# A change to a kernel

A Trainium2 kernel in raw Bass. Each change is traced through the code before it is run; then its result is given, and at the end why.

## The inputs

From the reference program:

~~~python
kernel_name = 'mk_recurrent_d1_jaxref_r4_3ddf59'
~~~

The reference program's inputs, by name, type and shape:

~~~text
L0_attn_hidden_states: float32 [4, 1024, 256]
L0_attn_attn_norm_w: float32 [256]
L0_attn_Wq: float32 [256, 1024]
L0_attn_Wk: float32 [256, 1024]
L0_attn_Wv: float32 [256, 1024]
L0_attn_Wo: float32 [1024, 256]
L0_attn_attn_out_norm_w: float32 [128]
L0_attn_mlp_norm_w: float32 [256]
L0_attn_Wgate: float32 [256, 1024]
L0_attn_Wup: float32 [256, 1024]
L0_attn_Wdown: float32 [1024, 256]
L0_ffn_w_gate: float32 [704, 256]
L0_ffn_w_up: float32 [704, 256]
L0_ffn_w_down: float32 [256, 704]
~~~

## The kernel

This version passes the check below. Parts that the changes do not touch are left out, as marked.

~~~python
from contextlib import ExitStack
import concourse.bass as bass
from concourse import mybir
ALU = mybir.AluOpType
ACT = mybir.ActivationFunctionType
AX_X = mybir.AxisListType.X
F32 = mybir.dt.float32
F32R = mybir.dt.float32r
U32 = mybir.dt.uint32
I32 = mybir.dt.int32
P = 128
BANK = 512
QUAD = 32
QUADS = P // QUAD
EPS = 1e-5
# ... lines 16 to 30 left out
    def cut(self, *shape):
        n = 1
        for d in shape:
            n *= d
        piece = self.tensor[:, self.at:self.at + n]
        self.at += n
        assert self.at <= self.width, (self.at, self.width)
        if len(shape) == 1:
            return piece
        names = "abcd"[:len(shape)]
        return piece.rearrange(f"p ({' '.join(names)}) -> p {' '.join(names)}",
                               **dict(zip(names, shape)))
def build(nc, x, attn_w, Wq, Wk, Wv, Wo, out_w, mlp_w, Wgate, Wup, Wdown, w_gate, w_up, w_down, out):
    batches, tokens, D = x.shape
    HD = Wq.shape[1]
    H = HD // P
    KD = D // P
# ... lines 48 to 54 left out
    CH = BANK // P
    TB = CH * P
    HALVES = tokens // TB
    BLOCKS = batches * HALVES
    STEPS = HALVES * H
# ... lines 60 to 66 left out
    x_blocks = x.rearrange("b (s c p) d -> (b s) p c d", p=P, c=CH)
# ... lines 68 to 70 left out
    kept_xq, kept_h2 = (nc.dram_tensor(name, (BLOCKS, QUADS, P, KD * CH * QUAD), F32).ap()
                        for name in ("kept_xq", "kept_h2"))
    kept_h4 = nc.dram_tensor("kept_h4", (2, QUADS, P, T4 * QUAD), F32).ap()
    PIECE_OF = ((1, 0), (1, 1), (0, 0), (0, 1), (2, 0), (2, 1))
    PIECE4 = (N4, N4, N4, N4, T4 // 2 * D, T4 // 2 * D)
    kept_w4 = [nc.dram_tensor(f"kept_w4_{m}", (P, PIECE4[m]), F32).ap() for m in range(len(PIECE_OF))]
    ctx = ExitStack()
    with ctx:
        def sb(name, shape, dt):
            return ctx.enter_context(nc.sbuf_tensor(name, shape, dt))
        def sem(name):
            return ctx.enter_context(nc.semaphore(name))
# ... lines 83 to 105 left out
        ident = sb("ident", [P, P], F32)
        causal = sb("causal", [P, 1, P], F32)
        nw_attn = sb("nw_attn", [P, KD], F32)
        nw_mlp = sb("nw_mlp", [P, KD], F32)
        nw_out = sb("nw_out", [P, 1], F32)
        eps = sb("eps", [P, 1], F32)
        warm = sb("warm", [P, 1], F32)
        WORK = 17500
        work = sb("work", [P, WORK], F32)
        one = Arena(work, WORK)
        x_in = one.cut(CH, D)
        v_sb = one.cut(2, CH, BANK)
        xn = one.cut(2, CH, D)
# ... lines 119 to 124 stand in the diff
        attn = one.cut(CH, P)
        oT = one.cut(CH, P)
        squares = one.cut(CH, P)
        squares16 = squares.rearrange("p c n -> p (c n)").bitcast(mybir.dt.bfloat16)\
            .rearrange("p (c d) -> p c d", c=CH)
        x2 = one.cut(CH, ROW)
        x2_end = one.at
        state = one.cut(CH - 1, P)
        carry = one.cut(H, P)
        assert one.at - not_yet >= 2 * WCOLS
        v_at = CH * D
        raw_w = [work[:, at:at + WCOLS].rearrange("p (k n) -> p k n", k=KD)
                 for at in (v_at, v_at + WCOLS, not_yet)]
# ... lines 138 to 144 stand in the diff
        down4_at = one.at
        w4_tile = one.cut(max(PIECE4))
        w4_scale = one.cut(3, max(PIECE4) // FP4_GROUP)
        grid_x = x_in.rearrange("p c d -> p (c d)")
        h_flat = h_sb.rearrange("p c d -> p (c d)")
        assert one.at - down4_at >= N4P and max(PIECE4) <= CH * D
        leaving = one.cut(QUADS, 2, CH * QUAD)
# ... lines 152 to 171 left out
        raw_gate4 = two.cut(KD, N4)
# ... lines 173 to 177 left out
        xq_in = two.cut(CH * D)
# ... lines 179 to 200 left out
        ps = ctx.enter_context(nc.psum_tensor("ps", [P, 8, BANK], F32))
        s_const = sem("s_const")
        def split_product(pe, out_ap, weight, activation, kinds, first, last, skip=False):
            for n, (wp, ap) in enumerate(PRODUCTS):
# ... lines 205 to 210 left out
        B_Q, B_K, B_V, B_SCORE, B_STATE, B_O, B_Y = 0, 1, 2, 3, 4, 5, 6
        B_TURN = B_V
# ... lines 213 to 219 stand in the diff
        w_parts = [(1, 0, FIRST), (0, 0, FIRST), (2, 0, BANK), (1, FIRST, HD), (0, FIRST, HD), (2, BANK, HD), (3, 0, D)]
        W_OUT = 6
        projections = ((Wq, wq), (Wk, wk), (Wv, wv), (Wo, wo))
        w_loaded = [sem(f"weight_part{i}_loaded") for i in range(len(w_parts))]
        w_hi, w_ready = sem("weight_hi_done"), sem("weight_ready")
        gu_loaded, gu_hi, gu_ready = sem("wgate_up_loaded"), sem("wgate_up_hi"), sem("wgate_up_ready")
# ... lines 226 to 234 stand in the diff
        k_done, k_ready = sem("k_done"), sem("k_ready")
        v_done, v_ready = sem("v_done"), sem("v_ready")
# ... lines 237 to 241 left out
        o_done, o_sq_ready, o_root_ready = sem("o_done"), sem("o_sq_ready"), sem("o_root_ready")
# ... lines 243 to 245 left out
        y_done, x2_summed, x2_sq_ready = sem("y_done"), sem("x2_summed"), sem("x2_sq_ready")
# ... lines 247 to 249 left out
        def updates(j):
            return CH if j < H else CH - 1
# ... lines 252 to 258 stand in the diff
        TMP, YY = 10, 11
        NEWTON = 4
        QUANTIZE = 9
        PIECES = len(PIECE_OF)
        B_GATE, B_UP, B_MLP, B_GATE4, B_UP4, B_TURN4, B_OUT4 = 0, 1, 2, 4, 5, 6, 7
        wdown_loaded, wdown_hi, wdown_ready = sem("wdown_loaded"), sem("wdown_hi"), sem("wdown_ready")
        w4_loaded, down4_loaded = sem("w_gate4_loaded"), sem("w_down4_loaded")
        w4_hi, w4_ready = sem("w4_hi"), sem("w4_ready")
        xq_loaded, h2_loaded, xb_loaded = sem("xq_loaded"), sem("h2_loaded"), sem("xb_loaded")
# ... lines 268 to 296 left out
                return ((B_GATE, B_SCORE), (B_GATE4, B_UP4))[e]
            return B_GATE4, UP4_BANKS[e]
# ... lines 299 to 313 stand in the diff
                    if not again:
                        sp.wait_ge(leaving_clear, 1)
# ... lines 316 to 319 left out
                    if o is not None:
                        sp.wait_ge(o_norm_ready, o)
                    sp.dma_start(moved.rearrange("b p x -> p b x"), leaving.rearrange("p b i x -> p b (i x)"))\
# ... lines 323 to 331 left out
                def attention_transfers(b, j, first, final):
                    t0, n0 = b * STEPS, b * HALVES
# ... lines 334 to 338 left out
                    if h == 0:
                        sp.wait_ge(gu_ready, n + 1)
                        if n:
                            sp.wait_ge(xq_stored, 16 * n)
                        else:
                            sp.wait_ge(h_turned, KD)
# ... lines 345 to 350 left out
                    if h == CH and 3 <= n <= PIECES:
                        sp.wait_ge(piece_ready, n)
                        sp.dma_start(kept_w4[n - 1], h_flat[:, 0:PIECE4[n - 1]]).then_inc(piece_stored, 16)
                    if h == (CH if n == BLOCKS - 1 else H - 1):
                        if n + 2 < BLOCKS:
                            sp.wait_ge(x_rounded, n + 1)
# ... lines 357 to 362 stand in the diff
                          .then_inc(h2_stored, 16)
                    if h in (CH + 1, CH + 2) and n < PIECES:
# ... lines 365 to 378 stand in the diff
                        sp.dma_start(raw_down4[0], kept_w4[4]).then_inc(down4_loaded, 16)
                        sp.wait_ge(h2_turned, BLOCKS)
                        sp.dma_start(raw_down4[1], kept_w4[5]).then_inc(down4_loaded, 16)
# ... lines 382 to 398 left out
                def load_turned(to, quads, done_sem):
                    for q in range(QUADS):
                        sp.dma_start(in_quads(to)[q * QUAD:(q + 1) * QUAD],
                                     quads[q].rearrange("(b p) x -> p b x", b=QUADS)).then_inc(done_sem, 16)
# ... lines 403 to 412 left out
                sp.wait_ge(o_done, batches * STEPS)
# ... lines 414 to 433 left out
                for n in range(BLOCKS):
                    exchange4(n * CH)
                    if n == 0:
                        sp.wait_ge(wdown_ready, 2)
                        sp.dma_start(xb, x_blocks[0]).then_inc(xb_loaded, 16)
                    if n == 2:
                        sp.wait_ge(h2_turned, BLOCKS + 1)
                        sp.dma_start(kept_h2[BLOCKS - 1].rearrange("a p x -> p a x"),
                                     leaving.rearrange("p a i x -> p a (i x)")).then_inc(h2_stored, 16)
# ... lines 443 to 445 left out
                    else:
                        sp.wait_ge(res_ready, n)
                        sp.dma_start(out_blocks[n - 1], res).then_inc(out_stored, 16)
                        sp.dma_start(xb, x_blocks[n]).then_inc(xb_loaded, 16)
# ... lines 450 to 472 left out
            def _(pool):
                pool.memset(ident[:, :], 0.0).then_inc(s_const, 1)
                pool.memset(causal[:, :, :], 1.0).then_inc(s_const, 1)
                pool.memset(eps[:, :], EPS).then_inc(s_const, 1)
                pool.memset(leaving[:, :, 1, :], 0.0).then_inc(leaving_clear, 1)
                pool.wait_ge(s_const, 3)
                pool.affine_select(out=ident[:, :], in_=ident[:, :], compare_op=ALU.not_equal, fill=1.0,
                                   base=0, pattern=[[-1, P]], channel_multiplier=1).then_inc(s_const, 1)
                pool.affine_select(out=causal[:, :, :], in_=causal[:, :, :], compare_op=ALU.is_ge, fill=0.0,
                                   base=0, pattern=[[0, 1], [1, P]], channel_multiplier=-1).then_inc(s_const, 1)
# ... lines 483 to 485 left out
                pool.memset(x2, 0.0).then_inc(x2_summed, 1)
                pool.sem_inc(product_ready, 1)
                for n in range(BLOCKS - 1):
                    pool.wait_ge(sum_read, n + 2)
                    for c in range(CH):
                        pool.wait_ge(g4_ready, n * CH + c + 2)
                        pool.tensor_tensor(res[:, c, :], res[:, c, :], g4[:, c, :], ALU.mult).then_inc(product_ready, 1)
# ... lines 493 to 498 left out
            def _(pe):
                def turn_h(k):
# ... lines 501 to 503 left out
                    done.then_inc(h_turned, 1)
                def project(w, bank, h, parity, done_sem):
# ... lines 506 to 528 left out
                    if h == H - 1:
                        done.then_inc(y_done, 1)
                pe.wait_ge(leaving_clear, 1)
# ... lines 532 to 548 stand in the diff
                    for wp in (HI, LO):
                        pe.matmul(ps[:, B_K, :], wk[:, wp, k, 0:P], hT[:, 0, HI, k, :], start=k == 0 and wp == HI,
                                  stop=False)
# ... lines 552 to 563 left out
                def gate_up4(n, c, halves=(0, 1), networks=(0, 1)):
                    for e in halves:
# ... lines 566 to 568 left out
                        for w, bank, done_sem in [both[i] for i in networks]:
# ... lines 570 to 574 left out
                            elif n == 0 and c == 0:
                                if e:
                                    pe.wait_ge(o_norm_ready, batches * STEPS)
                            elif n == 0 and c == 1:
                                pe.wait_ge(h4_ready, 2)
                                pe.wait_ge(x2_summed, BLOCKS + 1)
# ... lines 581 to 588 left out
                def score_and_project(b, j, final):
                    t0, n0 = b * STEPS, b * HALVES
# ... lines 591 to 593 left out
                    ahead = not (final and s == HALVES - 1)
# ... lines 595 to 600 left out
                    if h == CH and ahead:
                        pe.wait_ge(hT_ready, (n0 + s) * KD + 2 * KD)
# ... lines 603 to 613 left out
                    pe.wait_ge(v_ready, min(CH, STEPS - j) + t0 + j if final else t0 + j + CH)
                    if ahead or h < CH:
                        values(*((1, h, s) if h < CH else (0, h - CH, 1 - s)))
                def attend(b, j, first, final):
                    t0, n0 = b * STEPS, b * HALVES
                    h, s = j % H, j // H
                    ahead = not (final and s == HALVES - 1)
# ... lines 621 to 623 left out
                        pe.wait_ge(state_ready, b * UPDATES + updates_before(j))
                    for c in range(updates(j)):
                        done = pe.matmul(ps[:, B_STATE, c * P:(c + 1) * P], k_tok[:, c, :],
                                         v_sb[:, half, c, hv:hv + P], start=True, stop=True)
                    done.then_inc(ds_done, 1)
                    if h == CH - 1 and ahead:
                        pe.wait_ge(h_ready, n0 + s + 2)
                        pe.wait_ge(k_perm_ready, t0 + j + 2)
                        turn_h(0)
                        pe.wait_ge(attn_ready, t0 + j + 1)
                        turn_h(1)
                    pe.wait_ge(attn_ready, t0 + j + 1)
                    if not first or j:
                        pe.wait_ge(o_norm_ready, t0 + j)
                    for c in range(CH):
                        pe.matmul(ps[:, B_O, c * P:(c + 1) * P], attn[:, c, :], v_sb[:, half, c, hv:hv + P],
                                  start=c == 0, stop=s == 0 and c == 0, skip_group_check=True)
                    for c in range(0 if s else 1, CH):
                        before = carry[:, h, :] if c == 0 else state[:, c - 1, :]
# ... lines 643 to 646 left out
                    done.then_inc(o_done, 1)
                    if not first or j >= LAG:
                        if (j - LAG) % H == 0:
                            pe.wait_ge(w_ready, len(w_parts))
                            pe.wait_ge(x2_summed, n0 + s + 1)
# ... lines 652 to 737 left out
                pe.wait_ge(attn_ready, batches * STEPS)
# ... lines 739 to 770 left out
            @block.scalar
            def _(act):
# ... lines 773 to 779 stand in the diff
                    done.then_inc(h_ready, 1)
                def turned_hi(k, parity, value, banks=H_BANKS):
                    act.wait_ge(h_turned, value)
                    act.activation(hT[:, parity, HI, k, :], ps[:, banks[k], :], ACT.Copy,
# ... lines 784 to 790 stand in the diff
                def copy_k(value):
                    act.wait_ge(k_done, value)
                    act.activation(kT, ps[:, B_K, :], ACT.Copy).then_inc(k_ready, 1)
                def permute_k():
                    act.activation(k_perm,
                                   ps[:, B_K, :].rearrange("p (c b t) -> p c b t", b=QUADS, t=QUAD), ACT.Copy)\
                       .then_inc(k_perm_ready, 1)
                def copy_v(value, half, c, bank=B_V):
                    act.wait_ge(v_done, value)
                    act.activation(v_sb[:, half, c, :], ps[:, bank, :], ACT.Copy).then_inc(v_ready, 1)
                def o_hi(value):
                    act.wait_ge(oT_ready, value)
                    act.activation(onT[:, HI, :], oT.rearrange("p c n -> p (c n)"), ACT.Copy).then_inc(onT_hi, 1)
                def last_o_hi(value):
                    act.wait_ge(o_turned, value)
                    act.activation(onT[:, HI, :], ps[:, B_TURN, :], ACT.Copy).then_inc(onT_hi, 1)
                def o_root(value):
                    act.wait_ge(o_done, value)
# ... lines 809 to 817 left out
                def first_state(value, before):
# ... lines 819 to 821 left out
                    act.wait_ge(state_ready, before)
                    act.activation(state[:, 0, :], ps[:, B_STATE, 0:P], ACT.Copy).then_inc(state_ready, 1)
                def x2_squares(value):
                    act.wait_ge(x2_summed, value)
# ... lines 826 to 833 left out
                def normed_h2(value, to):
                    act.wait_ge(x2_ready, value)
                    if value <= BLOCKS:
                        act.wait_ge(xn_ready, min(value + 1, BLOCKS))
                        if value == BLOCKS:
                            act.wait_ge(x_rounded, BLOCKS)
                    else:
                        act.wait_ge(w4_ready, PIECES)
# ... lines 842 to 844 left out
                def xT_hi_of(n, turns):
                    for r in turns:
                        to, loaded, src, read = (xqT, xq_loaded, xq_in, (up4_done, n * 2 * CH)) if r < KD else \
                                                (h2T, h2_loaded, h2_in, (up_done, n * FT))
                        k = r % KD
                        if k == 0:
                            act.wait_ge(loaded, 16 * QUADS * (n + 1))
                            if n:
                                act.wait_ge(*read)
                            elif r == 0:
                                act.wait_ge(k_done, batches * STEPS)
                        act.activation(as_tokens(to[:, HI, k, :]), landed(src, k), ACT.Copy)\
                           .then_inc(xT_hi, 1)
                def weights4_hi(m, turned_piece):
# ... lines 859 to 862 left out
                    act.activation(to, turned_piece, ACT.Copy).then_inc(w4_hi, 1)
                def weight_hi(i):
                    n, c0, c1 = w_parts[i]
                    act.wait_ge(w_loaded[i], 16)
                    scale = nw_out[:, 0:1] if n == 3 else 1.0
                    act.activation(projections[n][1][:, HI, :, c0:c1], raw_w[n][:, :, c0:c1], ACT.Copy, scale=scale)\
                       .then_inc(w_hi, 1)
                def wgate_up_hi(b, s):
                    act.wait_ge(gu_loaded, 32 * (b * HALVES + s) + 32)
# ... lines 872 to 894 stand in the diff
                for i in range(4, len(w_parts)):
                    weight_hi(i)
# ... lines 897 to 900 left out
                def attention(b, j, first, final):
                    t0, n0 = b * STEPS, b * HALVES
                    h, s = j % H, j // H
                    last = j == STEPS - 1
                    ahead = not (final and s == HALVES - 1)
                    if final and last:
                        act.wait_ge(k_turned, 1)
                        act.wait_ge(ds_done, t0 + j)
                        act.activation(k_tok, chunks(ps[:, B_K, :]), ACT.Copy).then_inc(k_tok_ready, 1)
# ... lines 910 to 934 left out
                    if final and j == STEPS - LAG:
                        act.wait_ge(w4_loaded, 16 * KD)
                        act.wait_ge(k_tok_ready, t0 + j + 1)
                        act.wait_ge(oT_ready, t0 + j - 1)
                        for k in range(KD):
                            weights4_hi(2 + k, raw_gate4[:, k, :])
                        xT_hi_of(0, range(KD))
                    if final and last:
                        act.wait_ge(down4_loaded, 32)
                        act.wait_ge(q_done, batches * STEPS)
                        for k in range(2):
# ... lines 946 to 953 stand in the diff
                    attention(0, j, True, False)
                for b in range(batches - 1):
                    for j in range(ROLL, STEPS):
# ... lines 957 to 959 left out
                for j in range(ROLL, STEPS):
# ... lines 961 to 968 left out
                def hmT_hi(n, f):
                    act.wait_ge(hm_ready, n * FT + f + 1)
                    act.activation(hmT[:, f % 2, HI, :], hm, ACT.Copy).then_inc(hm_hi, 1)
# ... lines 972 to 992 left out
                act.sem_inc(g4_ready, 1)
# ... lines 994 to 997 left out
                def wdown_hi_of(i):
# ... lines 999 to 1001 left out
                    act.activation(wdown[:, HI, part, :], raw_wdown[:, part, :], ACT.Copy).then_inc(wdown_hi, 1)
# ... lines 1003 to 1042 left out
            def _(dve):
                def settled(ins, mine):
                    ins.then_inc(dve1, 1)
                    dve.wait_ge(dve1, mine.next())
                def inverse_root(arg, rt, to, mine, arg_ready=None):
                    y, u = small[:, YY, :], small[:, TMP, :]
                    settled(dve.reciprocal(y, small[:, rt, :]), mine)
                    settled(dve.tensor_tensor(u, y, y, ALU.mult), mine)
                    if arg_ready is not None:
# ... lines 1052 to 1087 stand in the diff
                                             hT[:, parity, HI, k, :].bitcast(F32), ALU.mult, ALU.subtract)\
                       .then_inc(hT_ready, 1)
                def o_lo(value):
                    dve.wait_ge(onT_hi, value)
                    dve.tensor_tensor(onT[:, LO, :], oT.rearrange("p c n -> p (c n)"), onT[:, HI, :].bitcast(F32),
                                      ALU.subtract).then_inc(onT_ready, 1)
                def last_o_lo(value):
                    dve.wait_ge(onT_hi, value)
                    dve.tensor_tensor(onT[:, LO, :], ps[:, B_TURN, :], onT[:, HI, :].bitcast(F32), ALU.subtract)\
                       .then_inc(onT_ready, 1)
                def residual(parity, value):
                    dve.wait_ge(y_done, value)
                    dve.wait_ge(x2_stored, value * 16)
                    dve.tensor_tensor(x2[:, :, 0:D], ps[:, B_Y:B_Y + 2, :].rearrange("p a (c d) -> p (a c) d", d=D),
                                      xn[:, parity, :, :], ALU.add).then_inc(x2_summed, 1)
                def x2_factor(value, mine):
# ... lines 1104 to 1106 left out
                    dve.sem_inc(x2_ready, 1)
# ... lines 1108 to 1117 left out
                def wgate_up_lo(b, s):
                    dve.wait_ge(gu_hi, b * HALVES + s + 1)
                    hi, lo = (r_gate_up[:, part, :, s, b * PIECE:(b + 1) * PIECE] for part in (HI, LO))
                    dve.scalar_tensor_tensor(lo, gu_piece, nw_mlp[:, s:s + 1], hi.bitcast(F32),
                                             ALU.mult, ALU.subtract).then_inc(gu_ready, 1)
# ... lines 1123 to 1135 left out
                def fp4_grid(data, g, mine):
                    settled(dve.tensor_scalar(g.bitcast(U32), data.bitcast(U32), EXPONENT, None, ALU.bitwise_and), mine)
                    settled(dve.tensor_scalar(g, g, 1.0, 1.5 * 2.0 ** 22, ALU.max, ALU.mult), mine)
                def fp4_add(data, g, mine, op=ALU.add):
                    settled(dve.tensor_tensor(data, data, g, op), mine)
                def fp4_scaled(data, scale):
                    return dve.tensor_tensor(groups_of(data), groups_of(data), wide(scale[:, 1, :]), ALU.mult)
                def turn_blocks(to, data, done_sem):
                    for k in range(KD):
# ... lines 1145 to 1162 stand in the diff
                def early_extras(b, j, mine):
                    h, s = j % H, j // H
                    n = b * HALVES + s
                    ahead, rounds_piece, final = n < BLOCKS - 1, 1 <= n <= PIECES, n == BLOCKS - 1
                    x_of_block = xn[:, s, :, :].rearrange("p c d -> p (c d)")
                    if rounds_piece:
                        piece, scale, grid_w = w4_of(n - 1)
                    if h == 0 and rounds_piece:
# ... lines 1171 to 1177 stand in the diff
                        x2_factor(n + 1, mine)
                    if h == 3 and rounds_piece:
                        fp4_add(piece, grid_w, mine, ALU.subtract)
# ... lines 1181 to 1185 left out
                    if h == CH + 1:
# ... lines 1187 to 1189 left out
                        elif rounds_piece:
                            dve.wait_ge(piece_stored, 16 * (n - KD))
# ... lines 1192 to 1206 left out
                def late_extras(b, j, mine):
                    h, s = j % H, j // H
                    n = b * HALVES + s
                    ahead, rounds_piece, final = n < BLOCKS - 1, 1 <= n <= PIECES, n == BLOCKS - 1
                    x_of_block = xn[:, s, :, :].rearrange("p c d -> p (c d)")
# ... lines 1212 to 1218 stand in the diff
                        fp4_scales(x_of_block, xq_new, x_scale, mine)
                    if h == 1:
                        wgate_up_lo(b, s)
                    if h == 1 and rounds_piece:
# ... lines 1223 to 1229 stand in the diff
                    if h == CH - 1 and rounds_piece:
                        settled(fp4_scaled(piece, scale), mine)
# ... lines 1232 to 1242 left out
                    if h == CH + 1 and final:
                        dve.wait_ge(xq_stored, 16 * n + 16)
# ... lines 1245 to 1249 left out
                    if h == CH + 3 and n < PIECES:
                        piece, scale, grid_w = w4_of(n)
# ... lines 1252 to 1254 left out
                def weights4_lo(m, turned_piece):
# ... lines 1256 to 1260 left out
                    if m < PIECES - 1:
                        dve.tensor_tensor(lo, turned_piece, hi.bitcast(F32), ALU.subtract).then_inc(w4_ready, 1)
# ... lines 1263 to 1267 left out
                    dve.tensor_scalar(lo[high, last, :].rearrange("p (o n) -> p o n", n=P),
                                      ident[high, :].rearrange("p (o n) -> p o n", o=1)
                                      .to_broadcast([P - REST4, D // P, P]), 0.0, None, ALU.mult)
                    dve.tensor_tensor(hi[high, last, :], turned_piece[high, last, :], hi[high, last, :].bitcast(F32),
                                      ALU.subtract).then_inc(w4_ready, 1)
                def turn_o():
                    dve.transpose(oT.rearrange("p c (a d) -> p c a d", a=QUADS), o_landed).then_inc(oT_ready, 1)
# ... lines 1275 to 1281 stand in the diff
                    n = n0 + s
                    ahead = not (final and s == HALVES - 1)
# ... lines 1284 to 1286 left out
                    if not (final and j == STEPS - 1):
# ... lines 1288 to 1300 left out
                    for c in range(updates(j)):
                        to = state[:, c, :] if c < CH - 1 else carry[:, h, :]
                        share = ps[:, B_STATE, c * P:(c + 1) * P]
                        if last is not None:
                            if c:
                                dve.wait_ge(state_ready, b * UPDATES + updates_before(j) + c)
                            dve.tensor_tensor(to, share, last, ALU.add).then_inc(state_ready, 1)
# ... lines 1308 to 1316 left out
                    if final and j >= PLAIN:
# ... lines 1318 to 1321 left out
                        dve.tensor_tensor(o_plain, ps[:, B_O, :].rearrange("p (c n) -> p c n", c=CH),
                                          factor.rearrange("p (c n) -> p c n", n=1).to_broadcast([P, CH, P]),
                                          ALU.mult).then_inc(o_norm_ready, 1)
                    else:
                        dve.wait_ge(moved_out, 16 * (t0 + j + 2))
                        dve.tensor_tensor(o_perm, ps[:, B_O, :].rearrange("p (c a d) -> p c a d", c=CH, a=QUADS),
                                          factor.rearrange("p (c a d) -> p c a d", a=1, d=1)
                                          .to_broadcast([P, CH, QUADS, QUAD]), ALU.mult).then_inc(o_norm_ready, 1)
# ... lines 1330 to 1361 left out
                def quantize_add(data):
                    dve.tensor_tensor(data, data, grid4, ALU.add).then_inc(dve2, 1)
# ... lines 1364 to 1381 left out
                def mlp_product(n, f):
                    dve.wait_ge(up_done, n * FT + f + 1)
                    dve.wait_ge(s_gate_ready, n * FT + f + 1)
                    dve.tensor_tensor(hm, ps[:, B_UP, :], s_gate, ALU.mult).then_inc(hm_ready, 1)
# ... lines 1386 to 1389 left out
                def product4(n, c, e):
# ... lines 1391 to 1393 left out
                    dve.tensor_tensor(h4[:, c % 2, e * HALF4:(e + 1) * HALF4], ps[:, banks4(n, c, e)[1], 0:HALF4],
                                      s_gate4[:, e, :], ALU.mult).then_inc(h4_ready, 1)
                def hq_lo(m):
                    dve.wait_ge(hq_hi, m + 1)
                    landing, to = hq_homes(m)
                    dve.tensor_tensor(to[:, LO, :, :].rearrange("p f (a t) -> p f a t", t=QUAD), turned4_sb(landing),
                                      to[:, HI, :, :].rearrange("p f (a t) -> p f a t", t=QUAD).bitcast(F32),
                                      ALU.subtract).then_inc(hqT_ready, 1)
                def last_hq_lo():
                    for i, (bank, f0, f1) in enumerate(((B_TURN4, 0, FIRST4), (B_OUT4, FIRST4, T4))):
                        dve.wait_ge(hq_hi, LAST4 + i + 1)
                        dve.tensor_tensor(hqT[:, LO, f0:f1, :],
                                          ps[:, bank, 0:(f1 - f0) * P].rearrange("p (f n) -> p f n", n=P),
                                          hqT[:, HI, f0:f1, :].bitcast(F32), ALU.subtract).then_inc(hqT_ready, 1)
                dve.sem_inc(sum_read, 1)
                dve.sem_inc(out_stored, 16)
# ... lines 1410 to 1414 left out
                def wdown_lo(i):
                    dve.wait_ge(wdown_hi, i + 1)
                    part = slice(i * FT // 2, (i + 1) * FT // 2)
                    dve.tensor_tensor(wdown[:, LO, part, :], raw_wdown[:, part, :], wdown[:, HI, part, :].bitcast(F32),
                                      ALU.subtract).then_inc(wdown_ready, 1)
                DVE_BLOCK = CH * (SCALE_STEPS + ROUND_STEPS)
                def networks(n, final):
                    mine = Tally(n * DVE_BLOCK)
                    for c in range(CH):
# ... lines 1424 to 1456 left out
                        if (n, c) == (2, 0):
                            dve.wait_ge(h2_ready, BLOCKS + 1)
                            dve.wait_ge(o_turned, STEPS - PLAIN - 1)
# ... lines 1460 to 1509 left out
~~~

## The check

Each version is built for the chip and then run in the instruction-level simulator with its race detector on. The run must end, and the outputs must be finite and agree with the reference within bounds. A version can fail by a data race, a semaphore race, a deadlock, NaN or inf, wrong values, a read of memory that it has not written, or a refusal by the build. The simulator fills memory that was never written with NaN and refuses most reads of bytes that still belong to an earlier tile.

## Change 1, to the kernel above

~~~diff
--- before.py
+++ after.py
@@ -119,6 +119,7 @@
         h_sb = one.cut(CH, D)
         qT_at = one.at
         qT = one.cut(2, TB)
+        factors = qT[:, 1, :].rearrange("p (c n) -> p c n", c=CH)
         kT = one.cut(TB)
         not_yet = one.at
         k_tok = one.cut(CH, P)
@@ -138,7 +139,8 @@
         raw_w.append(work[:, not_yet + WCOLS:not_yet + 2 * WCOLS].rearrange("p (h n) -> p h n", h=H))
         stats = one.cut(CH, 6)
         mv = one.cut(2, CH, 2)
-        rstd = one.cut(2, CH)
+        ln = one.cut(4, 2, CH)
+        ln_factor = one.cut(2, 2, CH)
         small = one.cut(12, CH)
         xq_new = one.cut(CH * D)
         x_scale = one.cut(3, CH * GX)
@@ -213,7 +215,8 @@
         H_BANKS, FIRST_H_BANKS = (B_K, B_SCORE), (B_STATE, B_SCORE)
         LAG, ROLL = 2, 3
         PLAIN = STEPS - LAG - 1
-        WARM = 9
+        WARM = 6
+        DVE_CENTRES = 1
         FIRST_V_BANKS = (B_O, B_STATE, B_TURN, B_Y)
         s_nw = sem("norm_weights_loaded")
         FIRST = 2 * P
@@ -226,9 +229,11 @@
         piece_loaded, piece_ready, piece_stored = sem("piece_loaded"), sem("piece_turned"), sem("piece_stored")
         x_rounded, xq_ready, xq_stored = sem("x_rounded"), sem("xq_turned"), sem("xq_stored")
         h2_ready, h2_turned, h2_stored = sem("h2_ready"), sem("h2_turned"), sem("h2_stored")
-        x_loaded, xn_ready, first_xn = sem("x_loaded"), sem("xn_ready"), sem("first_xn_chunks")
-        first_h = sem("first_h_chunks")
-        ln_arg_ready, ln_root_ready, rr_ready = sem("ln_arg_ready"), sem("ln_root_ready"), sem("rms_factor_ready")
+        x_loaded, xn_ready = sem("x_loaded"), sem("xn_ready")
+        first_x = [sem(f"first_x_chunk{c}_loaded") for c in range(CH)]
+        centred_by_dve, centred_by_act, diagonal = sem("first_x_centred_by_dve"), sem("first_x_centred_by_act"), sem("factor_diagonal")
+        minus_mean = sem("minus_mean_ready")
+        ln_arg_ready, ln_root_ready = sem("ln_arg_ready"), sem("ln_root_ready")
         h_ready, h_turned = sem("h_ready"), sem("h_turned")
         hT_hi, hT_ready = sem("hT_hi"), sem("hT_ready")
         q_done, q_ready = sem("q_done"), sem("q_ready")
@@ -252,7 +257,7 @@
         def updates_before(j):
             return sum(updates(i) for i in range(j))
         UPDATES = updates_before(STEPS)
-        LNA, LNR = 0, 1
+        LNA, LNR, LNY, LNU = 0, 1, 2, 3
         OA, OR, OS, RO = 2, 3, 4, 5
         XA, XR, XS = 6, 7, 8
         HR = 9
@@ -299,15 +304,11 @@
         with nc.Block() as block:
             @block.sync
             def _(sp):
-                sp.dma_start(x_in, x_blocks[0]).then_inc(x_loaded, 16)
+                for c in range(CH):
+                    sp.dma_start(x_in[:, c, :], x_blocks[0][:, c, :]).then_inc(first_x[c], 16)
                 for i, (n, c0, c1) in enumerate(w_parts):
                     w = projections[n][0].rearrange("(k p) n -> p k n", p=P)
                     sp.dma_start(raw_w[n][:, :, c0:c1], w[:, :, c0:c1]).then_inc(w_loaded[i], 16)
-                    if i == 1:
-                        for j, nw in enumerate((attn_w, mlp_w)):
-                            sp.dma_start((nw_attn, nw_mlp)[j][:, :], nw.rearrange("(k p) -> p k", p=P),
-                                         allow_slow_non_contiguous=True).then_inc(s_nw, 16)
-                        sp.dma_start(nw_out[:, :], out_w.rearrange("(p a) -> p a", a=1)).then_inc(s_nw, 16)
                 sp.wait_ge(xn_ready, 1)
                 sp.dma_start(x_in, x_blocks[1]).then_inc(x_loaded, 16)
                 def exchange(value, o=None, turned_o=None, again=True):
@@ -357,6 +358,14 @@
                             sp.dma_start(x_in, x_blocks[n + 2]).then_inc(x_loaded, 16)
                         sp.wait_ge(xq_ready, n + 1)
                         sp.dma_start(kept_xq[n].rearrange("a p x -> p a x"), in_quads(h_flat)).then_inc(xq_stored, 16)
+                    if final and j == STEPS - CH + 1:
+                        sp.wait_ge(piece_stored, 16 * (PIECES - 2))
+                        sp.wait_ge(o_done, b * STEPS + STEPS - CH)
+                        for k in range(KD):
+                            sp.dma_start(raw_gate4[:, k, :], kept_w4[2 + k]).then_inc(w4_loaded, 16)
+                        sp.wait_ge(xq_stored, 16)
+                        sp.wait_ge(x2_summed, BLOCKS)
+                        load_turned(xq_in, kept_xq[0], xq_loaded)
                     if h == CH + 1:
                         sp.wait_ge(h2_turned, n + 1)
                         sp.dma_start(kept_h2[(n + BLOCKS - 1) % BLOCKS].rearrange("a p x -> p a x"), in_quads(h_flat))\
@@ -365,14 +374,6 @@
                         if n:
                             sp.wait_ge(piece_ready, n)
                         load_piece(n, range(QUADS // 2) if h == CH + 1 else range(QUADS // 2, QUADS))
-                    if final and j == STEPS - CH + 1:
-                        sp.wait_ge(piece_stored, 16 * (PIECES - 2))
-                        sp.wait_ge(o_done, b * STEPS + STEPS - CH)
-                        for k in range(KD):
-                            sp.dma_start(raw_gate4[:, k, :], kept_w4[2 + k]).then_inc(w4_loaded, 16)
-                        sp.wait_ge(xq_stored, 16)
-                        sp.wait_ge(x2_summed, BLOCKS)
-                        load_turned(xq_in, kept_xq[0], xq_loaded)
                     if final and j == STEPS - LAG:
                         sp.wait_ge(piece_stored, 16 * (PIECES - 2))
                         sp.wait_ge(xq_ready, BLOCKS)
@@ -532,17 +533,15 @@
                 for i in range(WARM):
                     pe.matmul(ps[:, B_O, :], leaving[:, 0, 1, :], leaving[:, :, 1, :], start=True, stop=True)
                 pe.wait_ge(s_const, 5)
-                for c in range(CH):
-                    if c < CH - 1:
-                        pe.wait_ge(first_h, c + 1)
-                    else:
-                        pe.wait_ge(h_ready, 1)
-                    for k in range(KD):
-                        done = pe.transpose(ps[:, FIRST_H_BANKS[k], c * P:(c + 1) * P], h_sb[:, c, k * P:(k + 1) * P],
-                                            ident[:, :])
-                        if c == CH - 1:
-                            done.then_inc(h_turned, 1)
-                pe.matmul(ps[:, B_O, :], leaving[:, 0, 1, :], leaving[:, :, 1, :], start=True, stop=True)
+                pe.wait_ge(centred_by_dve, 1)
+                for k in range(KD):
+                    for c in range(CH):
+                        if c >= DVE_CENTRES:
+                            pe.wait_ge(centred_by_act, c - DVE_CENTRES + 1)
+                        pe.wait_ge(diagonal, c + 1)
+                        done = pe.matmul(ps[:, FIRST_H_BANKS[k], c * P:(c + 1) * P], h_sb[:, c, k * P:(k + 1) * P],
+                                         factors[:, c, :], start=True, stop=True)
+                    done.then_inc(h_turned, 1)
                 pe.wait_ge(w_ready, 1)
                 for k in range(KD):
                     pe.wait_ge(hT_hi, k + 1)
@@ -773,7 +772,7 @@
                 def chunks(t):
                     return t.rearrange("p (c n) -> p c n", c=CH)
                 def normed_h(parity, value):
-                    act.wait_ge(rr_ready, value - 1)
+                    act.wait_ge(xn_ready, value)
                     act.wait_ge(gu_ready, value)
                     for c in range(CH):
                         done = act.activation(h_sb[:, c, :], xn[:, parity, c, :], ACT.Copy, scale=small[:, HR, c:c + 1])
@@ -784,7 +783,7 @@
                                    scale=nw_attn[:, k:k + 1]).then_inc(hT_hi, 1)
                 def ln_sqrt(value):
                     act.wait_ge(ln_arg_ready, value)
-                    act.activation(small[:, LNR, :], small[:, LNA, :], ACT.Sqrt).then_inc(ln_root_ready, 1)
+                    act.activation(ln[:, LNR, :, :], ln[:, LNA, :, :], ACT.Sqrt).then_inc(ln_root_ready, 1)
                 def copy_q(value, slot):
                     act.wait_ge(q_done, value)
                     act.activation(qT[:, slot, :], ps[:, B_Q, :], ACT.Copy).then_inc(q_ready, 1)
@@ -872,23 +871,23 @@
                     act.activation(r_gate_up[:, HI, :, s, b * PIECE:(b + 1) * PIECE], gu_piece, ACT.Copy,
                                    scale=nw_mlp[:, s:s + 1])\
                        .then_inc(gu_hi, 1)
+                for j, nw in enumerate((attn_w, mlp_w)):
+                    act.dma_start((nw_attn, nw_mlp)[j][:, :], nw.rearrange("(k p) -> p k", p=P),
+                                  allow_slow_non_contiguous=True).then_inc(s_nw, 16)
+                act.dma_start(nw_out[:, :], out_w.rearrange("(p a) -> p a", a=1)).then_inc(s_nw, 16)
                 act.wait_ge(s_const, 5)
                 act.activation(warm[:, :], eps[:, :], ACT.Sqrt)
                 ln_sqrt(1)
+                act.wait_ge(minus_mean, 1)
+                for c in range(DVE_CENTRES, CH):
+                    done = act.activation(h_sb[:, c, :], x_in[:, c, :], ACT.Identity, bias=ln[:, LNU, 1, c:c + 1])
+                    done.then_inc(centred_by_act, 1)
                 weight_hi(0)
                 weight_hi(1)
-                ln_sqrt(2)
-                for c in range(CH):
-                    if c < CH - 1:
-                        act.wait_ge(first_xn, c + 1)
-                    else:
-                        act.wait_ge(xn_ready, 1)
-                    done = act.activation(h_sb[:, c, :], xn[:, 0, c, :], ACT.Copy, scale=small[:, HR, c:c + 1])
-                    done.then_inc(first_h if c < CH - 1 else h_ready, 1)
-                weight_hi(2)
                 act.wait_ge(s_nw, 48)
                 turned_hi(0, 0, 1, FIRST_H_BANKS)
                 turned_hi(1, 0, 2, FIRST_H_BANKS)
+                weight_hi(2)
                 weight_hi(3)
                 copy_k(1)
                 permute_k()
@@ -946,8 +945,8 @@
                             weights4_hi(4 + k, raw_down4[k])
                         last_o_hi(LAG)
                     o_root(t0 + j + 1)
-                    if h < 2 and ahead:
-                        ln_sqrt((n0 + s) * 2 + 2 + h + 1)
+                    if h == 0 and ahead:
+                        ln_sqrt(n0 + s + 2)
                     if h == 2 and ahead:
                         normed_h(1 - s, n0 + s + 2)
                 for j in range(ROLL):
@@ -1052,36 +1051,38 @@
                         dve.wait_ge(*arg_ready)
                     settled(dve.scalar_tensor_tensor(u, u, -0.5, small[:, arg, :], ALU.mult, ALU.mult), mine)
                     settled(dve.scalar_tensor_tensor(to, u, 1.5, y, ALU.add, ALU.mult), mine)
-                def ln_stats(parity, loaded, mine):
-                    dve.wait_ge(x_loaded, loaded)
-                    for c in range(CH):
+                def ln_stats(parity, n, mine):
+                    if n:
+                        dve.wait_ge(x_loaded, 16 * n)
+                    for c in range(CH):
+                        if n == 0:
+                            dve.wait_ge(first_x[c], 16)
                         done = dve.bn_stats(stats[:, c, :], x_in[:, c, :])
                     done.then_inc(dve1, 1)
                     dve.wait_ge(dve1, mine.next())
                     for c in range(CH):
                         done = dve.bn_aggr(mv[:, parity, c, :], stats[:, c, :])
                     settled(done, mine)
-                    dve.tensor_scalar(small[:, LNA, :], mv[:, parity, :, 1], EPS, None, ALU.add)\
+                    var = mv[:, parity, :, 1]
+                    dve.tensor_scalar(ln[:, LNA, 0, :], var, EPS, None, ALU.add)
+                    dve.tensor_scalar(ln[:, LNA, 1, :], var, 1.0 + EPS, EPS * EPS, ALU.mult, ALU.add)\
                        .then_inc(ln_arg_ready, 1)
-                def ln_second(parity, value, mine):
-                    dve.wait_ge(ln_root_ready, value)
-                    inverse_root(LNA, LNR, rstd[:, parity, :], mine)
-                    u = small[:, TMP, :]
-                    settled(dve.tensor_tensor(u, rstd[:, parity, :], rstd[:, parity, :], ALU.mult), mine)
-                    settled(dve.tensor_tensor(u, u, mv[:, parity, :, 1], ALU.mult), mine)
-                    dve.tensor_scalar(small[:, LNA, :], u, EPS, None, ALU.add).then_inc(ln_arg_ready, 1)
-                def normalize(parity, chunk_done=None):
+                def ln_roots(parity, n, mine):
+                    dve.wait_ge(ln_root_ready, n + 1)
+                    y, u = ln[:, LNY, :, :], ln[:, LNU, :, :]
+                    settled(dve.reciprocal(y, ln[:, LNR, :, :]), mine)
+                    settled(dve.tensor_tensor(u, y, y, ALU.mult), mine)
+                    settled(dve.scalar_tensor_tensor(u, u, -0.5, ln[:, LNA, :, :], ALU.mult, ALU.mult), mine)
+                    settled(dve.scalar_tensor_tensor(ln_factor[:, parity, :, :], u, 1.5, y, ALU.add, ALU.mult), mine)
+                def rms_factor(parity, mine):
+                    u = ln[:, LNU, 0, :]
+                    settled(dve.tensor_tensor(u, ln_factor[:, parity, 0, :], ln_factor[:, parity, 1, :], ALU.mult), mine)
+                    settled(dve.tensor_tensor(small[:, HR, :], u, ln[:, LNA, 0, :], ALU.mult), mine)
+                def normalize(parity):
                     for c in range(CH):
                         done = dve.tensor_scalar(xn[:, parity, c, :], x_in[:, c, :], mv[:, parity, c, 0:1],
-                                                 rstd[:, parity, c:c + 1], ALU.subtract, ALU.mult)
-                        if chunk_done is not None and c < CH - 1:
-                            done.then_inc(chunk_done, 1)
+                                                 ln_factor[:, parity, 0, c:c + 1], ALU.subtract, ALU.mult)
                     done.then_inc(xn_ready, 1)
-                def rms_factor(value, xn_value, mine):
-                    dve.wait_ge(ln_root_ready, value)
-                    inverse_root(LNA, LNR, small[:, HR, :], mine)
-                    dve.wait_ge(xn_ready, xn_value)
-                    dve.sem_inc(rr_ready, 1)
                 def turned_lo(k, parity, value, banks=H_BANKS):
                     dve.wait_ge(hT_hi, value)
                     dve.scalar_tensor_tensor(hT[:, parity, LO, k, :], ps[:, banks[k], :], nw_attn[:, k:k + 1],
@@ -1145,18 +1146,25 @@
                         done = dve.transpose(turned(to, k), by_quads(data, k))
                     done.then_inc(done_sem, 1)
                 before = Tally(0)
-                ln_stats(0, 16, before)
+                ln_stats(0, 0, before)
+                dve.tensor_scalar(ln[:, LNU, 1, :], mv[:, 0, :, 0], -1.0, None, ALU.mult).then_inc(minus_mean, 1)
                 dve.sem_inc(gu_ready, 1)
-                ln_second(0, 1, before)
-                dve.wait_ge(ln_root_ready, 2)
-                inverse_root(LNA, LNR, small[:, HR, :], before)
-                normalize(0, first_xn)
+                for c in range(DVE_CENTRES):
+                    done = dve.tensor_scalar(h_sb[:, c, :], x_in[:, c, :], mv[:, 0, c, 0:1], None, ALU.subtract)
+                done.then_inc(centred_by_dve, 1)
+                dve.wait_ge(centred_by_act, CH - DVE_CENTRES)
+                ln_roots(0, 0, before)
+                dve.wait_ge(s_const, 5)
+                for c in range(CH):
+                    dve.tensor_scalar(factors[:, c, :], ident[:, :], ln_factor[:, 0, 1, c:c + 1], None, ALU.mult)\
+                       .then_inc(diagonal, 1)
                 weight_lo(0)
                 weight_lo(1)
                 dve.wait_ge(s_nw, 48)
                 turned_lo(0, 0, 1, FIRST_H_BANKS)
                 turned_lo(1, 0, 2, FIRST_H_BANKS)
                 weight_lo(2)
+                normalize(0)
                 def turn_k(value):
                     dve.wait_ge(moved_in, 16 * QUADS * value)
                     dve.transpose(k_tok.rearrange("p c (a d) -> p c a d", a=QUADS), k_landed).then_inc(k_tok_ready, 1)
@@ -1171,7 +1179,8 @@
                         dve.wait_ge(xq_ready, n)
                         fp4_grid(piece, grid_w, mine)
                     if h == 1 and ahead:
-                        ln_second(1 - s, 2 * n + 3, mine)
+                        ln_roots(1 - s, n + 1, mine)
+                        rms_factor(1 - s, mine)
                     if h == 2 and n:
                         residual(1 - s, n)
                     if h == 3:
@@ -1212,7 +1221,7 @@
                     if rounds_piece:
                         piece, scale, grid_w = w4_of(n - 1)
                     if h == 0 and ahead:
-                        ln_stats(1 - s, (n + 2) * 16, mine)
+                        ln_stats(1 - s, n + 1, mine)
                     if h == (0 if final else CH):
                         if n:
                             dve.wait_ge(xq_ready, n)
@@ -1223,7 +1232,6 @@
                         fp4_add(piece, grid_w, mine)
                     if h == 2 and ahead:
                         normalize(1 - s)
-                        rms_factor(2 * n + 4, n + 2, mine)
                     if h == CH - 1 and ahead:
                         turned_lo(0, 1 - s, n * KD + KD + 1)
                         turned_lo(1, 1 - s, n * KD + KD + 2)
@@ -1275,7 +1283,6 @@
                 for i in range(3, W_OUT):
                     weight_lo(i)
                 dve.wait_ge(attn_cleared, 1)
-                dve.wait_ge(s_const, 5)
                 def attention(b, j, first, final, mine):
                     t0, n0 = b * STEPS, b * HALVES
                     h, s = j % H, j // H
~~~

### Trace

**Step 1. Inventory, in diff order.**
- Arena: `factors` names `qT[:, 1, :]`. `rstd` (8 columns) becomes `ln` (32) and `ln_factor` (16).
- `WARM` 9→6, new `DVE_CENTRES = 1`.
- Semaphores: `first_xn`, `first_h`, `rr_ready` go. `first_x[c]`, `centred_by_dve`, `centred_by_act`, `diagonal`, `minus_mean` come.
- Rows `LNY, LNU` are added in `ln`.
- SP: block 0 is loaded in four chunks and the norm weight loads leave SP. The `raw_gate4`/`xq_in` load moves ahead of the h2 store.
- PE: transposes of `h_sb` become matmuls against `factors`. The `first_h` and `h_ready` waits and one filler matmul go.
- ACT: `normed_h` waits on `xn_ready`. `ln_sqrt` covers two rows. The start-up issues the norm DMAs, centres chunks 1..3, and no longer writes the first `h_sb` with `h_ready`. One `ln_sqrt` per block remains.
- DVE: new statistics, roots and `rms_factor`. Start-up is reordered with `normalize(0)` after `weight_lo(2)`, and the later `s_const` wait is dropped.

**Step 2. Sizes.** `CH = 512/128 = 4`. The `x2` read of two banks as `(c d)` with CH chunks gives `D = 256`, so `KD = 2`. The extras reach `h == CH + 3`, and `H - 1` matches the last of them, so `H = 8`, `HD = 1024`, `WCOLS = 2048`.
Columns: `x_in` 0..1024, `v_sb` 1024..5120, `xn` 5120..7168, `h_sb` 7168..8192, `qT` 8192..9216, `kT` 9216..9728, `not_yet` 9728. `raw_w[0]` and `raw_w[1]` take 1024..5120 and `raw_w[2]` starts at 9728.
Does `factors` (8704..9216) hit a weight landing? It does not. The arena grows by 40 columns, 160 bytes per partition; the total has left-out terms and cannot be formed.

**Step 3. Arithmetic.** With variance v and r = rsqrt(v+e), the combined factor is r·rsqrt(v·r²+e) = rsqrt(v(1+e)+e²). The line `var, 1.0 + EPS, EPS * EPS, ALU.mult, ALU.add` is that argument. `rms_factor` forms r·r2·(v+e) = r2/r, the factor applied to `xn`. Centred x times a diagonal of r2 in the matmul gives the transposed, scaled chunk: `out = lhsT.T @ rhs`, with `h_sb` as lhsT. The values agree.

**Step 4. Start-up reads and writes.** Does ACT read `x_in` chunk 3 before it lands? DVE waits `first_x[3]` before `bn_stats`, and `minus_mean` follows. ACT waits `minus_mean`, which covers the loads.
`minus_mean` lives in `ln[:, LNU, 1, :]`, and `ln_roots` overwrites `LNU`. `dve.wait_ge(centred_by_act, CH - DVE_CENTRES)` asks for 3, exactly the three ACT increments, before that write.
`x_in` is refilled after `xn_ready >= 1`, which `normalize(0)` raises after that same wait, so the ACT reads are finished.

**Step 5. PE start-up.** At k=0, c=0 PE waits `centred_by_dve` 1 and `diagonal` 1; at c=3, `centred_by_act` 3 and `diagonal` 4. All are reached: DVE issues four diagonal writes after `s_const` 5. `h_turned` gets one increment per k, 1 then 2, which `turned_hi(0, 0, 1, ...)` and `turned_hi(1, 0, 2, ...)` wait for. The banks are `B_STATE` and `B_SCORE`, so ACT reading bank 4 while PE writes bank 3 is no collision.
ACT has `weight_hi(0)` and `weight_hi(1)` ahead of the turned copies, and neither needs PE. No cycle appears in the start-up.

**Step 6. Norm weights.** They are now issued on ACT, three increments of 16 to `s_nw`. Both readers wait for the full 48, so the count is complete before any use.

**Step 7. Removed `s_const` wait on DVE.** The new `dve.wait_ge(s_const, 5)` before `factors` is earlier in the same stream and covers later reads of `ident` and `causal`.

**Step 8. SP reorder.** At j = STEPS−3 = 13, h = 5 = CH+1, so both branches run in the same trip. The moved load needs `x2_summed` BLOCKS. The pool memset gives 1 and `residual` at h == 2 of blocks 1..BLOCKS−1 gives the rest, already issued by h = 5. `o_done` of b·STEPS+12 is met after j = 11. Nothing printed makes these depend on the h2 store.

**Step 9. Ledger of `h_ready`.** Which increments existed before? One at start-up, `done.then_inc(first_h if c < CH - 1 else h_ready, 1)`, and one per `normed_h`, `done.then_inc(h_ready, 1)`. Before the change: 1 after start-up, 2 after `normed_h(1 - s, 2)` in block 0.
After the change the start-up lines are gone. Their replacement increments `centred_by_act`. No added line on any engine increments `h_ready`.

The PE side still has, unchanged in `attend`:
`if h == CH - 1 and ahead: pe.wait_ge(h_ready, n0 + s + 2)`.
At b=0, s=0, h=3 this asks for 2.
ACT at h=2, block 0, calls `normed_h(1, 2)`: it waits `xn_ready` 2 and `gu_ready` 2, then raises `h_ready` from 0 to 1. The next call is at h=2 of block 1.

**Step 10. Can that next call come first?** It waits for `xn_ready` 3, hence DVE reaching late h=2 of block 1. ACT and DVE need PE outputs for each step; `o_root(t0 + j + 1)` waits `o_done`, and PE's `o_done` for j=3 is issued after the blocked wait. So ACT stops at j=3 at the latest. PE waits for an increment that ACT issues only at j=10. That is a cycle.
Could a left-out line add one? Those lines are common to both versions. In the old one the printed increments already make exactly n0+s+2 at this wait, so an extra one would have let it pass before `normed_h`. The printed lines give no such line.

**Step 11. Remaining places.** `rr_ready`'s removal is sound: in block 0, `rms_factor` settles `small[:, HR, :]` at early h=1, before `normalize` at late h=2 raises `xn_ready`, and `normed_h` waits for that. `ln_sqrt(n0 + s + 2)` pairs with one `ln_arg_ready` per block: 1 at start, 2 in block 0. `ln_root_ready` n+1 matches. The settled steps in start-up fall from 12 to 6; the later calls that use the `dve1` tally are left out and stay unjudged.
`copy_q` into slot 1 overwrites `factors` only after `q_done`, issued on PE behind the start-up matmuls, whose completion is in program order by the Trainium skill's TensorE page.

**Step 12. Weighing.** Start-up buffers, values and banks hold up. The certain fault is the lost first increment of `h_ready`: PE asks for 2 in block 0 at h=3 and only 1 can arrive, on every schedule. The forecast is a hang there.

Verdict before the run: it deadlocks (chance of passing: 4 in 100).

### Result

The version deadlocked.

~~~text
DeadlockException: Deadlock detected!
simulate(): machine quiescent with 21 timeline(s) still parked — deadlock:
  core 0 I-10850: parked on SemWait { wait: SyncWait { sync_type: semaphore, id: 137, ant_name: Some("hT_hi"), wait_mode: sem_ge_imm, wait_value: Some(3), wait_reg: None }, receive_overhead_ns: 7 }
  core 0 I-120: parked on SemWait { wait: SyncWait { sync_type: semaphore, id: 145, ant_name: Some("k_perm_ready"), wait_mode: sem_ge_imm, wait_value: Some(6), wait_reg: None }, receive_overhead_ns: 0 }
  core 0 I-1307: parked on SemWait { wait: SyncWait { sync_type: semaphore, id: 203, ant_name: Some("sum_read"), wait_mode: sem_ge_imm, wait_value: Some(2), wait_reg: None }, receive_overhead_ns: 8 }
  core 0 I-1688: parked on SemWait { wait: SyncWait { sync_type: semaphore, id: 135, ant_name: Some("h_ready"), wait_mode: sem_ge_imm, wait_value: Some(2), wait_reg: None }, receive_overhead_ns: 12 }
  core 0 I-8658: parked on SemWait { wait: SyncWait { sync_type: semaphore, id: 136, ant_name: Some("h_turned"), wait_mode: sem_ge_imm, wait_value: Some(3), wait_reg: None }, receive_overhead_ns: 8 }
[cut]
~~~

## Trying a fix

Step 9 found this fault: I-1688 is parked on `h_ready` at 2, PE's wait at h=3 of block 0, with no start-up increment left. `hT_hi` at 3 is DVE's dependent wait. A repair can supply that missing count; supplying it on ACT keeps every reader's numbering.

~~~diff
--- before.py
+++ after.py
@@ -888,4 +888,5 @@
                 turned_hi(0, 0, 1, FIRST_H_BANKS)
                 turned_hi(1, 0, 2, FIRST_H_BANKS)
+                act.sem_inc(h_ready, 1)
                 weight_hi(2)
                 weight_hi(3)
~~~

ACT raises `h_ready` to 1 after it has waited for `h_turned` 2, so the start-up use of `h_sb` is over. `normed_h(1, 2)` then gives exactly the 2 that PE asks for, and each later block adds one. The count cannot release PE before `normed_h`. What remains is a fault hidden behind the hang, such as a `dve1` count in left-out lines or a race in the moved SP loads; the printed waits show none. Chance of passing: 85 in 100.

The patched version passed the check.

The patched version passed, which confirms that the missing count was the fault; it was not run on a chip. The patch cures it: `act.sem_inc(h_ready, 1)` adds no wait and gives up no printed overlap or part of the change. PE's threshold in `attend` could be lowered by one instead, but no run shown here tested that. The pass turned up no `dve1` fault or race in the moved SP loads.

## Why change 1 failed

The rule comes from the code: a wait counts increments, so when a producer is dropped, its count has to be supplied elsewhere or every threshold on that semaphore that counted it has to drop with it. Before the change, the last chunk of the ACT start-up raised `h_ready` and supplied this count. The Trainium skill's page on debugging hangs lists unsatisfiable semaphore waits as a cause of hangs, so a chip would be expected to hang at this wait too.

The trace in hindsight. Steps 9 and 10 decided it, and both hold: one increment against a threshold of 2, and the next one only at j = 10. Step 2 takes `H = 8` from inference, though its defining lines are printed; the j = 13 of step 8 and the j = 10 rest on that. Step 10 rules out a hidden increment by argument, and both the first run and the pass of the patched version agree with it. Step 11 left the later use of the `dve1` tally open; the pass shows no fault there but does not show how the left-out calls use it.

To carry over. When code that used to increment a semaphore is removed or replaced, at start-up or elsewhere, list every remaining wait on that semaphore and recount its threshold from the new first increment, including waits in code that the diff does not touch.
